# A change to a kernel

A Trainium2 kernel in raw Bass. Each change is traced through the code before it is run; then its result is given, and at the end why.

## The inputs

From the reference program:

~~~python
kernel_name = 'mk_adaln_d1_jaxref_r8_4765b1'
~~~

The reference program's inputs, by name, type and shape:

~~~text
L0_attn_hidden_states: float32 [8, 256, 256]
L0_attn_Wq: float32 [256, 32, 64]
L0_attn_bq: float32 [32, 64]
L0_attn_Wk: float32 [256, 8, 64]
L0_attn_bk: float32 [8, 64]
L0_attn_Wv: float32 [256, 8, 64]
L0_attn_bv: float32 [8, 64]
L0_attn_Wo: float32 [32, 64, 256]
L0_attn_bo: float32 [256]
L0_attn_sinks: float32 [32]
L0_ffn_gate_w: float32 [256, 64]
L0_ffn_bias: float32 [64]
L0_ffn_w_gate: float32 [64, 256, 96]
L0_ffn_w_up: float32 [64, 256, 96]
L0_ffn_w_down: float32 [64, 96, 256]
L0_ffn_ws_gate: float32 [256, 96]
L0_ffn_ws_up: float32 [256, 96]
L0_ffn_ws_down: float32 [96, 256]
L0_c: float32 [8, 256]
L0_wmod: float32 [256, 1536]
~~~

## The kernel

This version passes the check below. Parts that the changes do not touch are left out, as marked.

~~~python
from contextlib import ExitStack
import numpy as np
import concourse.bass as bass
from concourse import mybir
F32, F32R, BF16, U32, I32 = (mybir.dt.float32, mybir.dt.float32r, mybir.dt.bfloat16,
                             mybir.dt.uint32, mybir.dt.int32)
ALU = mybir.AluOpType
ACT = mybir.ActivationFunctionType
AX = mybir.AxisListType
P = 128
B, S, M = 8, 256, 256
H, HKV, D = 32, 8, 64
R = H // HKV
NT = S // P
KM = M // P
QW = R * D
RW = QW + D
GW = RW + D
# ... lines 19 to 21 left out
E, K, F = 64, 6, 96
G, KG = 8, 4
CAP = 2 * (2 * 128 * K // E)
SLOTS = E * CAP
ROUTE_SCALE = 2.5
BIG = 1.0e30
NX = E + 2 * F
SEED = 0x5F3759DF
assert HKV == 8 and NT == 2 and KM == 2 and R == 4
class Tickets:
    def __init__(self):
        self.seq = 0
        self.count = [0, 0]
# ... lines 35 to 39 left out
        at = self.seq
# ... lines 41 to 45 left out
        self.count = [c + (MID_ROUNDS - 1) * self.per for c in self.count]
# ... lines 47 to 91 left out
def build(nc, t):
    xbuf = nc.dram_tensor("expert_rows_in", [SLOTS, M], F32, kind="Internal").ap()
    ybuf = nc.dram_tensor("expert_rows_out", [SLOTS, M], F32, kind="Internal").ap()
    mod_dram = nc.dram_tensor("modulation", [B, 6, M], F32, kind="Internal").ap()
    with ExitStack() as ctx:
        def sb(name, shape, dt=F32, c=ctx):
            return c.enter_context(nc.sbuf_tensor(name, shape, dt))
# ... lines 99 to 101 left out
        slot_weight = sb("slot_weight", [P, B * NT, K])
        w = dict(
            gate=[], up=[], down=[],
            loaded=[ctx.enter_context(nc.semaphore(f"weights_in{i}")) for i in range(RING)])
        for r in range(PREFETCHED):
            place_weights(sb, w, r)
        with ExitStack() as c:
            def sa(name, shape, dt=F32):
                return sb(name, shape, dt, c)
            k = dict(
                x=x, ident=ident, slot_index=slot_index, slot_weight=slot_weight,
                w_hi=sa("w_hi", [P, KM, HKV, GW], F32R), w_lo=sa("w_lo", [P, KM, HKV, GW], F32R),
                wo=sa("wo", [P, H * D // P, M]),
                bias=sa("bias", [P, HKV, GW]), bo=sa("bo", [P, M]),
                cos=sa("cos", [P, NT, D]), sin=sa("sin", [P, NT, D]),
                ident_r=sa("ident_r", [P, P], F32R), ident_b=sa("ident_b", [P, P], BF16),
                ones_b=sa("ones_b", [P, P], BF16), tri_b=sa("tri_b", [P, P], BF16),
                mask_b=sa("mask_b", [P, NT, P], BF16),
                sink=sa("sink", [P, HKV, R]), neg_sink=sa("neg_sink", [P, HKV, R]),
                w_router=sa("w_router", [P, KM, NX]), w_sdown=sa("w_sdown", [F, M]),
                r_bias=sa("r_bias", [P, E]), slot_base=sa("slot_base", [P, E]),
# ... lines 123 to 130 stand in the diff
def wait_alone(eng, semaphore, value, met):
    if not isinstance(value, int):
# ... lines 133 to 139 stand in the diff
        def sem(name):
            return c.enter_context(nc.semaphore(name))
        w_raw = sb("w_raw", [P, HKV, KM, GW])
        cond = sb("cond", [B, M])
        cond_e = sb("cond_e", [B, M])
        cond_s = sb("cond_s", [B, M])
        cond_t = sb("cond_t", [P, KM, B])
        w_mod = sb("w_mod", [P, KM, 6 * M])
# ... lines 148 to 154 stand in the diff
        tri = sb("tri", [P, P])
        mask = sb("mask", [P, NT, P])
        std = sb("std", [P, B * NT])
# ... lines 158 to 170 stand in the diff
            sp.dma_start(k["ident"][:], t["ident"]).then_inc(small_in, 16)
            sp.dma_start(w_mod[:], t["wmod"].rearrange("(k p) n -> p k n", p=P)).then_inc(mod_in, 16)
# ... lines 173 to 213 stand in the diff
            def link(ins):
                link_count[0] += 1
                ins.then_inc(cond_step, 1)
# ... lines 217 to 221 left out
            link(nc.vector.tensor_tensor(cond_s[:], cond_e[:], cond[:], ALU.mult))
            dve.wait_ge(cond_turned, 1)
            nc.vector.tensor_copy(cond_t[:], ps_t[:]).then_inc(cond_copied, 1)
            dve.wait_ge(x_in, 16)
# ... lines 226 to 232 stand in the diff
                                  ps_m[:].rearrange("b a m -> b (a m)")).then_inc(mod_step, 1)
            dve.wait_ge(mod_step, 1)
            scales = mod[:].rearrange("b (l a) m -> b l a m", l=2)[:, :, 1]
            gates = mod[:].rearrange("b (l a) m -> b l a m", l=2)[:, :, 2]
            nc.vector.tensor_scalar_add(scales, scales, 1.0).then_inc(mod_step, 1)
            nc.vector.tensor_scalar(sign[:], gates, 0.0, 2.0, ALU.is_ge, ALU.mult).then_inc(mod_step, 1)
            nc.vector.scalar_tensor_tensor(size[:], gates, -1.0, gates, ALU.mult, ALU.max).then_inc(mod_step, 1)
# ... lines 240 to 243 left out
            nc.vector.tensor_tensor(gates, size[:], sign[:], ALU.mult).then_inc(mod_step, 2)
            dve.wait_ge(stat_step, 2 * B * NT)
# ... lines 246 to 248 left out
            link(nc.vector.tensor_tensor(nwt[:], rstd[:], rstd[:], ALU.mult))
            link(nc.vector.tensor_scalar_add(std[:], mv[:, :, 1], EPS))
            link(nc.vector.tensor_tensor(nwt[:], nwt[:], std[:], ALU.mult))
            link(nc.vector.tensor_scalar(nwt[:], nwt[:], -0.5, 1.5, ALU.mult, ALU.add))
            link(nc.vector.tensor_tensor(rstd[:], rstd[:], nwt[:], ALU.mult))
            link(nc.vector.scalar_tensor_tensor(nmr[:], mv[:, :, 0], -1.0, rstd[:], ALU.mult, ALU.mult))
            dve.wait_ge(const_in, 16 * N_CONST)
            nc.vector.tensor_scalar_mul(k["neg_sink"][:], k["sink"][:], -1.0).then_inc(neg_done, 1)
            nc.vector.tensor_copy(k["ident_r"][:], k["ident"][:]).then_inc(idr_done, 1)
            nc.vector.tensor_copy(k["ident_b"][:], k["ident"][:]).then_inc(idr_done, 1)
# ... lines 259 to 265 stand in the diff
        def _(pe):
            pe.wait_ge(small_in, 32)
            pe.wait_ge(cond_step, 3)
# ... lines 269 to 272 left out
            pe.wait_ge(mod_in, 16)
            for n in range(3):
                for m in range(KM):
# ... lines 276 to 282 stand in the diff
        def sb(name, shape, dt=F32):
            return c.enter_context(nc.sbuf_tensor(name, shape, dt))
        def psum(name, shape):
# ... lines 286 to 292 stand in the diff
        qk_raw = sb("qk_raw", [P, NT, RW])
        v = sb("v", [P, 4, NT, D + 1])
        rope_a = sb("rope_a", [P, NT, RW])
# ... lines 296 to 311 left out
        st2 = sb("st2", [P, NT, 6])
        mv2 = sb("mv2", [P, NT, 2])
        var2 = sb("var2", [P, NT])
# ... lines 315 to 321 stand in the diff
        sg = sb("sg", [P, NT, E + F])
        hs = sb("hs", [P, NT, F])
        hs_t = sb("hs_t", [F, S])
        shared = sb("shared", [P, NT, M])
        sbias = sb("sbias", [P, NT, E])
# ... lines 327 to 332 left out
        cand = sb("cand", [P, NT, E])
        etop = sb("etop", [P, NT, 8])
        erep = sb("erep", [P, NT, E])
        sel = sb("sel", [P, NT, E], BF16)
        taken = sb("taken", [P, E], BF16)
        wsum = sb("wsum", [P, NT])
        weight = sb("weight", [P, NT, E])
        pos = sb("pos", [P, NT, E])
# ... lines 341 to 347 stand in the diff
        tb = [psum(f"tb{i}", [P, 512]) for i in range(2)]
        sc = [psum(f"sc{i}", [P, 2, S]) for i in range(2)]
        po = [psum(f"po{i}", [P, 512]) for i in range(NT)]
        op = psum("op", [P, NT, M])
        mod_a_in, mod_b_in, gate_a_in = sem("mod_a_in"), sem("mod_b_in"), sem("gate_a_in")
        preset, h_scaled, h_mult, h_ready, ht_hi_done, ht_ready = (
            sem(n) for n in ("preset", "h_scaled", "h_mult", "h_ready", "ht_hi_done", "ht_ready"))
        proj_done, proj_read, v_read, sin_done, cos_done, roped, qk_hi_done, qk_lo_done, key_again_done = (
            sem(n) for n in ("proj_done", "proj_read", "v_read", "sin_done", "cos_done", "roped", "qk_hi_done", "qk_lo_done", "key_again_done"))
        filled = [sem(f"filled{i}") for i in range(2)]
        drained = [sem(f"drained{i}") for i in range(2)]
        scores_done, row_max_done, neg_max_done, sink_arg_done, probs_done, sink_exp_done = (
            sem(n) for n in ("scores_done", "row_max_done", "neg_max_done", "sink_arg_done", "probs_done", "sink_exp_done"))
        pv_done, denom_done, heads_done, op_done = (sem(n) for n in ("pv_done", "denom_done", "heads_done", "op_done"))
        attn_read, attn_gated, x1_done, norm_step, seed_done, h2_scaled, h2_mult, h2_done = (
            sem(n) for n in ("attn_read", "attn_gated", "x1_done", "norm_step", "seed_done", "h2_scaled", "h2_mult", "h2_done"))
        sg_exp, rs_copied, sg_step, hs_step, shared_gated, x_done = (
            sem(n) for n in ("sg_exp", "rs_copied", "sg_step", "hs_step", "shared_gated", "x_done"))
        route_step, sel_done, pos_copied, scattered, index_done = (
            sem(n) for n in ("route_step", "sel_done", "pos_copied", "scattered", "index_done"))
        block = c.enter_context(nc.Block())
        def rounds(eng, step, start, end):
# ... lines 370 to 372 left out
            for b, section in enumerate(("first", "second")):
                for l in range(HKV):
                    step(section, l, b, b * HKV + AHEAD + l, l)
# ... lines 376 to 394 left out
        def wait_apart(eng, semaphore, value):
            wait_alone(eng, semaphore, value, preset)
        @block.sync
        def _(sp):
            def load_a(b):
                sp.dma_start(mod_a[:], mod_dram[bass.ds(b, 1), 0:2].to_broadcast((P, 2, M))).then_inc(mod_a_in, 16)
            def load_gate(b):
                sp.dma_start(gate_a[:], mod_dram[bass.ds(b, 1), 2:3].to_broadcast((P, 1, M))).then_inc(gate_a_in, 16)
            def load_b(b):
                sp.dma_start(mod_b[:], mod_dram[bass.ds(b, 1), 3:6].to_broadcast((P, 3, M))).then_inc(mod_b_in, 16)
            def step(section, tag, b, n, l):
                if l == 0:
                    if section != "last":
                        sp.wait_ge(h_ready, 2 * b + 2)
                        load_a(b + 1)
                    if section != "first":
                        sp.wait_ge(x1_done, b)
                    load_gate(b)
                    if not isinstance(b, int) or b > 1:
                        sp.wait_ge(shared_gated, b - 1)
                    if section != "first":
                        load_b(b - 1)
            def end():
# ... lines 418 to 424 stand in the diff
        @block.gpsimd
# ... lines 426 to 432 stand in the diff
                nc.gpsimd.tensor_tensor(h_norm[:], h_norm[:], mod_a[:, 0:1].to_broadcast((P, NT, M)), ALU.add)\
                    .then_inc(h_ready, 2)
            def rope_cos(n, i):
                pool.wait_ge(proj_read, 2 * n + i + 1)
                if not (isinstance(n, int) and n == 0):
                    pool.wait_ge(key_again_done, n)
                nc.gpsimd.tensor_tensor(rope_a[:, i].rearrange("p (h d) -> p h d", d=D),
                                        qk_raw[:, i].rearrange("p (h d) -> p h d", d=D),
                                        k["cos"][:, i:i + 1].to_broadcast((P, R + 1, D)), ALU.mult).then_inc(cos_done, 1)
            def rope_add(n, i):
                pool.wait_ge(cos_done, 2 * n + i + 1)
                pool.wait_ge(sin_done, 2 * n + i + 1)
                nc.gpsimd.tensor_tensor(rope_a[:, i], rope_a[:, i], rope_b[:, i], ALU.add).then_inc(roped, 1)
            def rope_lo(n, par, i):
                pool.wait_ge(qk_hi_done, 2 * n + i + 1)
                full = rope_a[:, i].rearrange("p (h d) -> p h d", d=D)
                split(nc.gpsimd, qk_split[:, par, i, 0:2 * R + 1:2], qk_split[:, par, i, 1:2 * R + 2:2], full)\
                    .then_inc(qk_lo_done, 1)
            def residual(b):
                pool.wait_ge(attn_read, b + 1)
                pool.wait_ge(gate_a_in, 16 * (b + 1))
                nc.gpsimd.tensor_tensor(attn[:], attn[:], gate_a[:].to_broadcast((P, NT, M)), ALU.mult)\
                    .then_inc(attn_gated, 1)
                wait_apart(pool, attn_gated, b + 1)
                xb = x[:, bass.ds(b * NT, NT)]
                nc.gpsimd.tensor_tensor(xb, xb, attn[:], ALU.add).then_inc(x1_done, 1)
            def norm2_modulate(b):
                pool.wait_ge(h2_scaled, 2 * b + 2)
                pool.wait_ge(mod_b_in, 16 * (b + 1))
                nc.gpsimd.tensor_tensor(h2[:], h2[:], mod_b[:, 1:2].to_broadcast((P, NT, M)), ALU.mult)\
                    .then_inc(h2_mult, 1)
                pool.wait_ge(h2_mult, b + 1)
                nc.gpsimd.tensor_tensor(h2[:], h2[:], mod_b[:, 0:1].to_broadcast((P, NT, M)), ALU.add)\
                    .then_inc(h2_done, 1)
            def shared_act(b):
                pool.wait_ge(sg_step, 3 * b + 3)
                pool.wait_ge(rs_copied, b + 1)
                nc.gpsimd.tensor_tensor(hs[:], sg[:, :, E:], rs[:, :, E:E + F], ALU.mult).then_inc(hs_step, 1)
                pool.wait_ge(hs_step, 2 * b + 1)
                nc.gpsimd.tensor_tensor(hs[:], hs[:], rs[:, :, E + F:], ALU.mult).then_inc(hs_step, 1)
            def add_shared(b):
                wait_apart(pool, shared_gated, b + 1)
                xb = x[:, bass.ds(b * NT, NT)]
# ... lines 476 to 481 stand in the diff
                        h2[:, i], None, bounds_check=SLOTS - 1, oob_is_err=False).then_inc(scattered, 16)
            pairs = [(i, j) for i in range(NT) for j in range(K)]
            def step(section, tag, b, n, l):
# ... lines 485 to 492 left out
                if ffn and l == 7:
                    scatter(b - 1, pairs[10:])
# ... lines 495 to 502 left out
                if ffn and l == 5:
                    scatter(b - 1, pairs[:5])
                if ffn and l == 6:
                    scatter(b - 1, pairs[5:10])
# ... lines 507 to 517 left out
            def end():
# ... lines 519 to 522 left out
                pool.wait_ge(scattered, 16 * NT * K * B)
            rounds(pool, step, start, end)
        @block.scalar
        def _(act):
            def copy_out(section, name, b, dst, width=512, rows=P):
                bank = await_full(act, section, name, b)
                nc.scalar.activation(dst, tb[bank][0:rows, 0:width], ACT.Copy).then_inc(drained[bank], 1)
            def norm_scale(b):
                if not isinstance(b, int) or b > 0:
                    act.wait_ge(ht_ready, b)
                for i in range(NT):
                    nc.scalar.activation(h_norm[:, i], x[:, bass.ds(b * NT + i, 1)], ACT.Identity,
                                         bias=k["nmr"][:, bass.ds(b * NT + i, 1)],
                                         scale=k["rstd"][:, bass.ds(b * NT + i, 1)]).then_inc(h_scaled, 1)
# ... lines 537 to 540 left out
            def qk_high(n, par, i):
# ... lines 542 to 545 left out
                nc.scalar.activation(qk_split[:, par, i, 0:2 * R + 1:2], rope_a[:, i].rearrange("p (h d) -> p h d", d=D),
                                     ACT.Copy).then_inc(qk_hi_done, 1)
# ... lines 548 to 566 left out
            def norm2_scale(b):
                act.wait_ge(norm_step, NORM_STEPS * (b + 1))
                if not isinstance(b, int) or b > 0:
                    act.wait_ge(scattered, 16 * NT * K * b)
# ... lines 571 to 573 left out
            def router_out(section, b, fb):
                bank = await_full(act, section, "RS", b)
                full = tb[bank][:, :].rearrange("p (i n) -> p i n", i=NT)
                nc.scalar.activation(sg[:], full[:, :, 0:E + F], ACT.Exp, scale=-1.0).then_inc(sg_exp, 1)
                nc.scalar.activation(rs[:], full, ACT.Copy).then_inc(rs_copied, 1)
# ... lines 579 to 637 left out
        def _(dve):
            def copy_out(section, name, b, dst, width=512):
                bank = await_full(dve, section, name, b)
                nc.vector.tensor_copy(dst, tb[bank][:, 0:width]).then_inc(drained[bank], 1)
# ... lines 642 to 656 left out
            def rope_sin(n, i):
# ... lines 658 to 662 left out
                sn = k["sin"][:, i:i + 1].rearrange("p o (e d) -> p o e d", e=2).to_broadcast((P, R + 1, 2, D // 2))
                nc.vector.tensor_tensor(b2, q2, sn, ALU.mult).then_inc(sin_done, 1)
            def row_maxima(n, par, i, pair):
                dve.wait_ge(scores_done, 2 * (2 * n + i) + pair + 1)
                nc.vector.tensor_reduce(row_max[:, par, i, 2 * pair:2 * pair + 2], sc[pair][:], AX.X, ALU.max)\
                    .then_inc(row_max_done, 1)
            def negate_maxima(n, g, par, i):
                dve.wait_ge(row_max_done, 2 * (2 * n + i) + 2)
                nc.vector.scalar_tensor_tensor(neg_max[:, par, i], row_max[:, par, i], -1.0,
                                               k["neg_sink"][:, g], ALU.mult, ALU.min).then_inc(neg_max_done, 1)
            def sink_exponents(n, g, par):
                dve.wait_ge(neg_max_done, 2 * n + 2)
                nc.vector.tensor_tensor(sink_arg[:, par], neg_max[:, par],
                                        k["sink"][:, g:g + 1].to_broadcast((P, NT, R)), ALU.add)\
                    .then_inc(sink_arg_done, 1)
            def normalise(n, par, i):
# ... lines 679 to 681 left out
                d = denom[:, i].unsqueeze(2)
                nc.vector.tensor_tensor(d, full[:, :, D:D + 1], sink_exp[:, par, i].unsqueeze(2), ALU.add)\
                    .then_inc(denom_done, 1)
                dve.wait_ge(denom_done, 2 * (2 * n + i) + 1)
                nc.vector.reciprocal(denom[:, i], denom[:, i]).then_inc(denom_done, 1)
                dve.wait_ge(denom_done, 2 * (2 * n + i) + 2)
                nc.vector.tensor_tensor(heads[:, par, i].rearrange("p (h d) -> p h d", d=D), full[:, :, 0:D],
# ... lines 689 to 694 stand in the diff
                    .then_inc(attn_read, 1)
            class Chain:
                def __init__(self, semaphore, total):
                    self.semaphore, self.total, self.done = semaphore, total, 0
                def __call__(self, fb, *instructions):
                    for ins in instructions:
                        ins.then_inc(self.semaphore, 1)
                        self.done += 1
                    wait_apart(dve, self.semaphore, self.total * fb + self.done)
                    if self.done == self.total:
                        self.done = 0
            norm, pick = Chain(norm_step, NORM_STEPS), Chain(route_step, ROUTE_STEPS)
            two = range(NT)
            def norm2_stats(b):
                dve.wait_ge(x1_done, b + 1)
                if not isinstance(b, int) or b > 0:
                    dve.wait_ge(h2_scaled, 2 * b)
                norm(b, *[nc.vector.bn_stats(st2[:, i], x[:, bass.ds(b * NT + i, 1)]) for i in two])
                norm(b, *[nc.vector.bn_aggr(mv2[:, i], st2[:, i]) for i in two])
            def norm2_guess(b):
                norm(b, nc.vector.tensor_scalar_add(var2[:], mv2[:, :, 1], EPS))
                norm(b, nc.vector.tensor_scalar(z2[:].bitcast(I32), var2[:].bitcast(I32), 1, None,
                                                ALU.logical_shift_right))
                norm(b, nc.vector.tensor_scalar(y2[:].bitcast(I32), z2[:].bitcast(I32), -1.0, float(SEED),
                                                ALU.mult, ALU.add))
            def norm2_newton(b):
                norm(b, nc.vector.tensor_tensor(z2[:], y2[:], y2[:], ALU.mult))
                norm(b, nc.vector.scalar_tensor_tensor(z2[:], z2[:], -0.5, var2[:], ALU.mult, ALU.mult))
# ... lines 723 to 725 left out
            def sigmoid_scores(b):
# ... lines 727 to 729 left out
                nc.vector.reciprocal(sg[:, :, 0:E], sg[:, :, 0:E]).then_inc(sg_step, 1)
                dve.wait_ge(sg_step, 3 * b + 2)
            def sigmoid_gate(b):
                nc.vector.reciprocal(sg[:, :, E:], sg[:, :, E:]).then_inc(sg_step, 1)
# ... lines 734 to 741 left out
                pick(fb, nc.vector.tensor_tensor(sbias[:], sg[:, :, 0:E], k["r_bias"][:].unsqueeze(1).to_broadcast((P, NT, E)), ALU.add))
# ... lines 743 to 753 left out
            def route_experts(fb):
                pick(fb, *[nc.vector.max(etop[:, i], cand[:, i]) for i in two])
                pick(fb, nc.vector.memset(etop[:, :, K:], -BIG))
                pick(fb, *[nc.vector.match_replace(erep[:, i], etop[:, i], cand[:, i], -2.0 * BIG) for i in two])
                pick(fb, nc.vector.tensor_tensor(erep[:], erep[:], cand[:], ALU.not_equal))
                pick(fb, nc.vector.tensor_tensor(each(sel), each(erep), gmask[:].unsqueeze(3).to_broadcast(full), ALU.mult))
                dve.sem_inc(sel_done, 1)
            def route_weights(fb):
                pick(fb, nc.vector.tensor_tensor(weight[:], sg[:, :, 0:E], sel[:], ALU.mult))
                pick(fb, nc.vector.tensor_reduce(wsum[:], weight[:], AX.X, ALU.add))
                pick(fb, nc.vector.reciprocal(wsum[:], wsum[:]))
                pick(fb, nc.vector.scalar_tensor_tensor(weight[:], weight[:], ROUTE_SCALE,
                                                        wsum[:].unsqueeze(2).to_broadcast((P, NT, E)), ALU.mult, ALU.mult))
            def route_slots(fb):
                dve.wait_ge(pos_copied, fb + 1)
                pick(fb, nc.vector.scalar_tensor_tensor(valid[:], pos[:], float(CAP), sel[:], ALU.is_lt, ALU.mult),
                     nc.vector.tensor_tensor(key[:], pos[:], k["slot_base"][:].unsqueeze(1).to_broadcast((P, NT, E)), ALU.add),
                     nc.vector.tensor_tensor(taken[:], taken[:], sel[:, 0], ALU.add))
                pick(fb, nc.vector.tensor_tensor(key[:], key[:], valid[:], ALU.mult),
                     nc.vector.tensor_tensor(weight[:], weight[:], valid[:], ALU.mult),
                     nc.vector.tensor_tensor(taken[:], taken[:], sel[:, 1], ALU.add))
                pick(fb, *[nc.vector.max(ktop[:, i], key[:, i]) for i in two])
            def route_index(fb):
                if not isinstance(fb, int) or fb > 0:
                    dve.wait_ge(scattered, 16 * NT * K * fb)
                pick(fb, nc.vector.tensor_scalar(kmiss[:], ktop[:], 0.0, 1.0e6, ALU.is_equal, ALU.mult))
                pick(fb, nc.vector.scalar_tensor_tensor(kmiss[:], ktop[:], -1.0, kmiss[:], ALU.add, ALU.add))
                pick(fb, nc.vector.tensor_copy(scatter_index[:], kmiss[:]),
                     nc.vector.tensor_copy(k["slot_index"][:, bass.ds(fb * NT, NT)], kmiss[:]))
# ... lines 783 to 793 stand in the diff
                    dve.wait_ge(x_done, fb)
                nc.vector.tensor_tensor(shared[:], tb[bank][:, :].rearrange("p (i m) -> p i m", i=NT),
                                        mod_b[:, 2:3].to_broadcast((P, NT, M)), ALU.mult).then_inc(shared_gated, 1)
                dve.wait_ge(shared_gated, fb + 1)
                dve.sem_inc(drained[bank], 1)
            def ffn_part(section, b, l, at):
                fb = b - 1
                if (l, at) == (0, 0):
# ... lines 802 to 804 left out
                if (l, at) == (0, 1):
                    norm2_newton(fb)
                if (l, at) == (0, 2):
                    norm2_newton(fb)
                    norm2_shift(fb)
                if (l, at) == (2, 1):
                    sigmoid_scores(fb)
                    release_rs(section, b, fb)
                if (l, at) == (2, 2):
                    sigmoid_gate(fb)
                if (l, at) == (3, 0):
                    route_bests(fb)
                    route_groups(fb)
                if (l, at) == (4, 0):
                    route_candidates(fb)
                    route_experts(fb)
                if (l, at) == (4, 1):
                    route_weights(fb)
                if (l, at) == (5, 0):
                    route_slots(fb)
                    route_index(fb)
                if (l, at) == (5, 1):
                    shared_out(section, b, fb)
# ... lines 828 to 835 stand in the diff
                if exists(n + 2):
                    add_bias(n + 2, group_of(l, n, 2), group_of(l, n, 2) % 4, 0)
                if exists(n):
# ... lines 839 to 878 left out
            def end():
# ... lines 880 to 892 left out
                route_weights(fb)
                route_slots(fb)
# ... lines 895 to 901 stand in the diff
        def _(pe):
            def claim(section, name, b):
# ... lines 904 to 915 left out
            def project(nb, n, g, i):
                pe.wait_ge(ht_ready, nb + 1)
                if not (isinstance(n, int) and n == 0 and i == 0):
# ... lines 919 to 921 left out
                terms = [(a, w, m) for m in range(KM) for a, w in
                         ((ht_hi, k["w_hi"]), (ht_hi, k["w_lo"]), (ht_lo, k["w_hi"]))]
# ... lines 924 to 969 left out
            def values(section, names, b, n, quad, i):
# ... lines 971 to 973 left out
                if not (isinstance(n, int) and n == 0):
# ... lines 975 to 981 left out
            def turn_heads(section, name, b, n, par):
# ... lines 983 to 986 left out
                        last = nc.tensor.transpose(tb[bank][:, m * S + i * P:m * S + (i + 1) * P],
                                                   heads[:, par, i, m * P:(m + 1) * P], ident[:])
# ... lines 989 to 994 stand in the diff
                    for m in range(QW // P):
                        last = nc.tensor.matmul(op[:, i], heads_t[:, m, i * P:(i + 1) * P],
                                                k["wo"][:, g * (QW // P) + m],
                                                start=(g == 0 and i == 0 and m == 0),
                                                stop=(g == HKV - 1 and m == QW // P - 1), skip_group_check=True)
                last.then_inc(op_done, 1)
            def turn_norm2(section, b, fb):
# ... lines 1002 to 1005 left out
                        last = nc.tensor.transpose(tb[bank][:, m * S + i * P:m * S + (i + 1) * P],
                                                   h2[:, i, m * P:(m + 1) * P], ident[:])
# ... lines 1008 to 1013 stand in the diff
                        last = nc.tensor.matmul(tb[bank][:, i * NX:(i + 1) * NX], h2_t[:, m, i * P:(i + 1) * P],
                                                k["w_router"][:, m], start=(m == 0), stop=(m == KM - 1))
# ... lines 1016 to 1022 left out
            def positions(section, b, fb):
                pe.wait_ge(sel_done, fb + 1)
                bank = claim(section, "POS", b)
                for i in range(NT):
                    out = tb[bank][:, i * E:(i + 1) * E]
# ... lines 1028 to 1032 left out
            def shared_down(section, b):
                await_drained(pe, section, "HST", b)
                bank = claim(section, "SD", b)
                for i in range(NT):
                    last = nc.tensor.matmul(tb[bank][:, i * M:(i + 1) * M], hs_t[:, i * P:(i + 1) * P],
                                            k["w_sdown"][:], start=True, stop=True)
# ... lines 1039 to 1105 left out
                turn_shared("end", 0, B - 1)
                positions("end", 0, B - 1)
                shared_down("end", 0)
# ... lines 1109 to 1115 stand in the diff
NCHUNK = E // CHUNK
HALF = CS // 2
WEIGHT_LOADS = 3
# ... lines 1119 to 1123 left out
def load_weights(sp, t, w, a, r):
    e = bass.ds(a * CHUNK, CHUNK)
    sp.dma_start(w["gate"][r][:], t["w_gate"].rearrange("e (p k) f -> p e (k f)", k=KM)[:, e]).then_inc(w["loaded"][r], 16)
    sp.dma_start(w["up"][r][:], t["w_up"].rearrange("e (p k) f -> p e (k f)", k=KM)[:, e]).then_inc(w["loaded"][r], 16)
    sp.dma_start(w["down"][r][:], t["w_down"].rearrange("e f m -> f e m")[:, e]).then_inc(w["loaded"][r], 16)
def experts(nc, t, w, x, ident, slot_index, slot_weight, xbuf, ybuf, mod_dram):
    with ExitStack() as c:
        def sb(name, shape, dt=F32):
            return c.enter_context(nc.sbuf_tensor(name, shape, dt))
        def sem(name):
            return c.enter_context(nc.semaphore(name))
# ... lines 1135 to 1141 left out
        has_slot = sb("has_slot", [P, B * NT, K], BF16)
        ones = sb("ones", [P, 1], BF16)
        any_slot = sb("any_slot", [1, B * NT, K])
        n_gathers = sb("n_gathers", [1, B * NT])
        n_gathers_i = sb("n_gathers_i", [1, B * NT], I32)
        arrived = sb("arrived", [1, B // 2, 2])
        n_arrivals = sb("n_arrivals", [1, B // 2, 2], I32)
        gathered = sb("gathered", [P, 2, NT, K, M])
# ... lines 1150 to 1157 left out
        rows_in = [sem(f"rows_in{i}") for i in range(RING)]
        turned, turned_out, hidden_done, exp_done, act_step, hid_done, down_done = (
            sem(n) for n in ("turned", "turned_out", "hidden_done", "exp_done", "act_step", "hid_done", "down_done"))
        out_act, out_dve, stored = sem("out_act"), sem("out_dve"), [sem(f"stored{i}") for i in range(2)]
        flagged, counted, count_step = sem("flagged"), sem("counted"), sem("count_step")
        gate_in, cleared, picked, sum_step, result_done = (
            sem(n) for n in ("gate_in", "cleared", "picked", "sum_step", "result_done"))
        gathered_in, written, summed = ([sem(f"{n}{i}") for i in range(2)] for n in ("gathered_in", "written", "summed"))
# ... lines 1166 to 1181 left out
        def _(sp):
            def load_rows(a, r):
                sp.dma_start(rows[:, r], x_rows[:, bass.ds(a, 1)]).then_inc(rows_in[r], 16)
            def refill(a, r):
                if exists(a + RING):
                    sp.wait_ge(down_done, 2 * a + 2)
# ... lines 1188 to 1193 left out
            sp.dma_start(gate[:], mod_dram[:, 5].unsqueeze(0).to_broadcast((P, B, M))).then_inc(gate_in, 16)
            chunks(sp, refill)
            out = t["out"].rearrange("(t p) m -> p t m", p=P)
            with sp.Fori(0, B // 2) as i:
                for par in range(2):
                    b = i * 2 + par
                    sp.wait_ge(result_done, b + 1)
                    sp.dma_start(out[:, bass.ds(b * NT, NT)], result[:, par]).then_inc(written[par], 16)
            for par in range(2):
                sp.wait_ge(written[par], 16 * B // 2)
        @block.tensor
        def _(pe):
# ... lines 1206 to 1208 left out
            def turn_rows(a, r):
                pe.wait_ge(rows_in[r], 16 * (a // RING + 1) if isinstance(a, int) else 16 * ((a - r) // RING + 1))
                if not is_first(a, 2):
                    pe.wait_ge(turned_out, a - 1)
                for m in range(KM):
                    for h in range(2):
                        src = rows[:, r, h].rearrange("s (p k) -> s k p", k=KM)[:, m]
# ... lines 1216 to 1218 left out
            def gate_up(a, r):
                par = r % 2
                pe.wait_ge(w["loaded"][r], 16 * WEIGHT_LOADS * (a // RING + 1) if isinstance(a, int)
# ... lines 1222 to 1233 left out
            def down(a, r):
# ... lines 1235 to 1239 left out
                elif a == 1:
                    pe.wait_ge(count_step, 1)
# ... lines 1242 to 1259 left out
        def _(act):
            def rows_out(a, r):
# ... lines 1262 to 1264 left out
                nc.scalar.activation(rows_t[:, r % 2].rearrange("p k s -> p (k s)"), pt[r % 2][:, 0:KM * CS],
                                     ACT.Copy).then_inc(turned_out, 1)
# ... lines 1267 to 1271 left out
            def out_half(a, r):
# ... lines 1273 to 1276 left out
                nc.scalar.activation(out_rows[:, par, 0:2].rearrange("s e m -> s (e m)"), pd[2 * par][0:CAP, :],
                                     ACT.Copy).then_inc(out_act, 1)
            def store(a, r):
                act.wait_ge(out_act, a + 1)
                act.wait_ge(out_dve, a + 1)
                act.dma_start(y_rows[:, bass.ds(a * CHUNK, CHUNK)], out_rows[:, r % 2]).then_inc(stored[r % 2], 16)
# ... lines 1283 to 1292 left out
            chunks(act, step)
        @block.vector
# ... lines 1295 to 1308 stand in the diff
                                    n_gathers[:].rearrange("o (b n) -> o b n", n=NT), AX.X, ALU.add).then_inc(count_step, 1)
            for i in range(1, B // 2):
                dve.wait_ge(count_step, 4 + i)
                nc.vector.tensor_tensor(arrived[:, i], arrived[:, i], arrived[:, i - 1], ALU.add).then_inc(count_step, 1)
            dve.wait_ge(count_step, 4 + B // 2)
            nc.vector.tensor_scalar_mul(n_arrivals[:], arrived[:], 16.0).then_inc(count_step, 1)
            dve.wait_ge(count_step, 5 + B // 2)
            def hidden(a, r):
# ... lines 1317 to 1322 left out
                nc.vector.tensor_tensor(ex[:, par], ex[:, par], pg[par][0:F, 0:CS], ALU.mult).then_inc(act_step, 1)
                dve.wait_ge(act_step, 3 * a + 3)
                nc.vector.tensor_tensor(hid[:, par], ex[:, par], pg[par][0:F, CS:2 * CS], ALU.mult)\
# ... lines 1326 to 1339 left out
            def combine(b, par, i):
                nc.vector.tensor_copy(wts[:, par], slot_weight[:, bass.ds(b * NT, NT)]).then_inc(sum_step, 1)
                dve.wait_ge(sum_step, STEPS * b + 1)
                arrivals = dve.value_load(n_arrivals[0:1, bass.ds(i, 1), par], min_val=16, max_val=16 * NT * K * B)
                dve.wait_ge(gathered_in[par], arrivals)
                for j in range(K):
                    for n in range(NT):
                        out, g, wt = total[:, par, n], gathered[:, par, n, j], wts[:, par, n, j:j + 1]
                        if j == 0:
                            ins = nc.vector.tensor_scalar(out, g, wt, None, ALU.mult)
                        else:
                            dve.wait_ge(sum_step, STEPS * b + 1 + NT * (j - 1) + n + 1)
                            ins = nc.vector.scalar_tensor_tensor(out, g, wt, out, ALU.mult, ALU.add)
                        ins.then_inc(sum_step, 1)
                dve.wait_ge(sum_step, STEPS * b + 1 + NT * K)
                dve.sem_inc(summed[par], 1)
                nc.vector.tensor_tensor(total[:, par], total[:, par], gate[:, bass.ds(b, 1)].to_broadcast((P, NT, M)),
                                        ALU.mult).then_inc(sum_step, 1)
                dve.wait_ge(sum_step, STEPS * (b + 1))
                if not isinstance(i, int):
                    dve.wait_ge(written[par], 16 * i)
                nc.vector.tensor_tensor(result[:, par], total[:, par], x[:, bass.ds(b * NT, NT)], ALU.add)\
                    .then_inc(result_done, 1)
            for par in range(2):
                combine(par, par, 0)
            with dve.Fori(1, B // 2) as i:
                for par in range(2):
# ... lines 1367 to 1372 stand in the diff
                pool.wait_ge(stored[par], 16 * NCHUNK // 2)
            def gather_rows(par, n, j):
                nc.gpsimd.indirect_dma_start(
                    gathered[:, par, n, j], None, ybuf,
                    bass.IndirectOffsetOnAxis(ap=index[:, par, n, j:j + 1], axis=0),
                    bounds_check=SLOTS - 1, oob_is_err=False).then_inc(gathered_in[par], 16)
            def gather(b, par, i):
                if not isinstance(i, int):
                    pool.wait_ge(summed[par], i)
# ... lines 1382 to 1390 stand in the diff
                gather(par, par, 0)
            with pool.Fori(1, B // 2) as i:
                for par in range(2):
                    gather(i * 2 + par, par, i)
def constants():
# ... lines 1396 to 1403 left out
    return {
        "cos": tiles(np.concatenate([cos, cos], 1)), "sin": tiles(np.concatenate([-sin, sin], 1)),
        "ident": np.eye(P, dtype=np.float32), "tri": (i < j).astype(np.float32), "mask": mask.astype(np.float32),
        "slot_base": (np.arange(E) * CAP + 1).astype(np.float32)[None, :],
    }
def kernel(**inputs):
# ... lines 1410 to 1413 left out
    wq = turn(a["L0_attn_Wq"]).reshape(M, HKV, QW)
    wk, wv = turn(a["L0_attn_Wk"]), a["L0_attn_Wv"]
    bq = turn(a["L0_attn_bq"]).reshape(HKV, QW)
# ... lines 1417 to 1439 left out
~~~

## The check

Each version is built for the chip and then run in the instruction-level simulator with its race detector on. The run must end, and the outputs must be finite and agree with the reference within bounds. A version can fail by a data race, a semaphore race, a deadlock, NaN or inf, wrong values, a read of memory that it has not written, or a refusal by the build. The simulator fills memory that was never written with NaN and refuses most reads of bytes that still belong to an earlier tile.

## Change 1, to the kernel above

~~~diff
--- before.py
+++ after.py
@@ -123,8 +123,11 @@
                 mean=sa("mean", [P, B * NT]), rstd=sa("rstd", [P, B * NT]),
                 nmr=sa("nmr", [P, B * NT]),
             )
-            setup(nc, t, k, xbuf, mod_dram)
-            attention(nc, t, k, w, xbuf, mod_dram)
+            late = {n: c.enter_context(nc.semaphore(n)) for n in ("wo_in", "zero_out", "ffn_in", "first_mod_in")}
+            zero = sa("zero", [P, M])
+            k["mod_a"] = sa("mod_a", [P, 2, M])
+            setup(nc, t, k, late, zero, xbuf, mod_dram)
+            attention(nc, t, k, w, late, xbuf, mod_dram)
         experts(nc, t, w, x, ident, slot_index, slot_weight, xbuf, ybuf, mod_dram)
 def split(dve_or_pool, hi, lo, full):
     return dve_or_pool.tensor_tensor(lo, full, hi.bitcast(F32), ALU.subtract)
@@ -133,7 +136,7 @@
         value = eng.to_reg(value)
     eng.wait_ge(met, 1)
     eng.wait_ge(semaphore, value)
-def setup(nc, t, k, xbuf, mod_dram):
+def setup(nc, t, k, late, zero, xbuf, mod_dram):
     with ExitStack() as c:
         def sb(name, shape, dt=F32):
             return c.enter_context(nc.sbuf_tensor(name, shape, dt))
@@ -148,7 +151,6 @@
         mod = sb("mod", [B, 6, M])
         sign = sb("sign", [B, 2, M])
         size = sb("size", [B, 2, M])
-        zero = sb("zero", [P, M])
         stats = sb("stats", [P, B * NT, 6])
         mv = sb("mv", [P, B * NT, 2])
         eps = sb("eps", [P, 1])
@@ -158,13 +160,15 @@
         nwt = sb("nwt", [P, B * NT])
         ps_t = c.enter_context(nc.psum_tensor("ps_cond", [P, KM, B], F32))
         ps_m = c.enter_context(nc.psum_tensor("ps_mod", [B, 3, 512], F32))
-        small_in, x_in, mod_in, w_in, wo_in = (sem(n) for n in ("small_in", "x_in", "mod_in", "w_in", "wo_in"))
-        const_in, zeroed, zero_out = sem("const_in"), sem("zeroed"), sem("zero_out")
+        small_in, x_in, mod_in = (sem(n) for n in ("small_in", "x_in", "mod_in"))
+        w_in = [sem(f"w_in{g}") for g in range(HKV)]
+        const_in, zeroed = sem("const_in"), sem("zeroed")
         cond_exp, cond_step, cond_turned, cond_copied = (sem(n) for n in ("cond_exp", "cond_step", "cond_turned", "cond_copied"))
         mod_done, mod_step, mod_out, hi_done, lo_done = (sem(n) for n in ("mod_done", "mod_step", "mod_out", "hi_done", "lo_done"))
         stat_step, std_done, eps_set, neg_done, idr_done = (sem(n) for n in ("stat_step", "std_done", "eps_set", "neg_done", "idr_done"))
         block = c.enter_context(nc.Block())
-        N_CONST = 11
+        N_CONST = 5
+        DVE_LO = 3
         @block.sync
         def _(sp):
             sp.dma_start(cond[:], t["c"]).then_inc(small_in, 16)
@@ -173,41 +177,46 @@
             sp.dma_start(k["x"][:], t["x"].rearrange("(t p) m -> p t m", p=P)).then_inc(x_in, 16)
             for name, dst, src in (
                 ("bias", k["bias"][:].rearrange("p g w -> p (g w)"), t["bias"].to_broadcast((P, HKV * GW))),
-                ("bo", k["bo"][:], t["bo"].to_broadcast((P, M))),
                 ("cos", k["cos"][:], t["cos"]), ("sin", k["sin"][:], t["sin"]),
                 ("tri", tri[:], t["tri"]), ("mask", mask[:], t["mask"]),
                 ("sink", k["sink"][:].rearrange("p g r -> p (g r)"), t["sinks"].to_broadcast((P, H))),
-                ("w_router", k["w_router"][:], t["w_router"].rearrange("(k p) n -> p k n", p=P)),
-                ("w_sdown", k["w_sdown"][:], t["ws_down"]),
-                ("r_bias", k["r_bias"][:], t["r_bias"].to_broadcast((P, E))),
-                ("slot_base", k["slot_base"][:], t["slot_base"].to_broadcast((P, E))),
             ):
                 sp.dma_start(dst, src).then_inc(const_in, 16)
-            sp.dma_start(k["wo"][:], t["wo"].rearrange("(d p) m -> p d m", p=P)).then_inc(wo_in, 16)
-            sp.wait_ge(zeroed, 1)
-            sp.dma_start(xbuf.rearrange("(p n) m -> p n m", p=P),
-                         zero[:].unsqueeze(1).to_broadcast((P, SLOTS // P, M))).then_inc(zero_out, 16)
             sp.wait_ge(mod_step, 8)
             sp.dma_start(mod_dram, mod[:]).then_inc(mod_out, 16)
             sp.wait_ge(mod_out, 16)
-            sp.wait_ge(zero_out, 16)
-            sp.wait_ge(wo_in, 16)
+            sp.dma_start(k["mod_a"][:], mod_dram[0:1, 0:2].to_broadcast((P, 2, M))).then_inc(late["first_mod_in"], 16)
+            sp.dma_start(k["wo"][:], t["wo"].rearrange("(d p) m -> p d m", p=P)).then_inc(late["wo_in"], 16)
+            for dst, src in (
+                (k["bo"][:], t["bo"].to_broadcast((P, M))),
+                (k["w_router"][:], t["w_router"].rearrange("(k p) n -> p k n", p=P)),
+                (k["w_sdown"][:], t["ws_down"]),
+                (k["r_bias"][:], t["r_bias"].to_broadcast((P, E))),
+                (k["slot_base"][:], t["slot_base"].to_broadcast((P, E))),
+            ):
+                sp.dma_start(dst, src).then_inc(late["ffn_in"], 16)
+            sp.wait_ge(zeroed, 1)
+            sp.dma_start(xbuf.rearrange("(p n) m -> p n m", p=P),
+                         zero[:].unsqueeze(1).to_broadcast((P, SLOTS // P, M))).then_inc(late["zero_out"], 16)
             sp.wait_ge(const_in, 16 * N_CONST)
         @block.gpsimd
         def _(pool):
             pool.memset(zero[:], 0.0).then_inc(zeroed, 1)
+            for g in range(DVE_LO, HKV):
+                pool.wait_ge(hi_done, g + 1)
+                split(nc.gpsimd, k["w_hi"][:, :, g], k["w_lo"][:, :, g], w_raw[:, g]).then_inc(lo_done, 1)
         @block.scalar
         def _(act):
-            for g in range(HKV):
-                act.dma_start(w_raw[:, g], t["wqkv"][g].rearrange("(k p) w -> p k w", p=P)).then_inc(w_in, 16)
             act.wait_ge(small_in, 32)
             nc.scalar.activation(cond_e[:], cond[:], ACT.Exp, scale=-1.0).then_inc(cond_exp, 1)
+            for g in range(HKV):
+                act.dma_start(w_raw[:, g], t["wqkv"][g].rearrange("(k p) w -> p k w", p=P)).then_inc(w_in[g], 16)
+            for g in range(HKV):
+                act.wait_ge(w_in[g], 16)
+                nc.scalar.activation(k["w_hi"][:, :, g], w_raw[:, g], ACT.Copy).then_inc(hi_done, 1)
             act.wait_ge(stat_step, 2 * B * NT)
             act.wait_ge(eps_set, 1)
             nc.scalar.activation(std[:], mv[:, :, 1], ACT.Sqrt, bias=eps[:]).then_inc(std_done, 1)
-            act.wait_ge(w_in, 16 * HKV)
-            for g in range(HKV):
-                nc.scalar.activation(k["w_hi"][:, :, g], w_raw[:, g], ACT.Copy).then_inc(hi_done, 1)
         @block.vector
         def _(dve):
             link_count = [0]
@@ -226,7 +235,7 @@
             for i in range(B * NT):
                 nc.vector.bn_stats(stats[:, i], k["x"][:, i]).then_inc(stat_step, 1)
             for i in range(B * NT):
-                dve.wait_ge(stat_step, i + B * NT)
+                dve.wait_ge(stat_step, i + 1)
                 nc.vector.bn_aggr(mv[:, i], stats[:, i]).then_inc(stat_step, 1)
             dve.wait_ge(mod_done, 1)
             nc.vector.tensor_copy(mod[:].rearrange("b a m -> b (a m)"),
@@ -259,7 +268,7 @@
             nc.vector.tensor_copy(k["tri_b"][:], tri[:]).then_inc(idr_done, 1)
             nc.vector.tensor_copy(k["mask_b"][:], mask[:]).then_inc(idr_done, 1)
             nc.vector.memset(k["ones_b"][:], 1.0).then_inc(idr_done, 1)
-            for g in range(HKV):
+            for g in range(DVE_LO):
                 dve.wait_ge(hi_done, g + 1)
                 split(nc.vector, k["w_hi"][:, :, g], k["w_lo"][:, :, g], w_raw[:, g]).then_inc(lo_done, 1)
         @block.tensor
@@ -276,7 +285,7 @@
                     last = nc.tensor.matmul(ps_m[:, n], cond_t[:, m], w_mod[:, m, n * 512:(n + 1) * 512],
                                             start=(m == 0), stop=(m == KM - 1))
             last.then_inc(mod_done, 1)
-def attention(nc, t, k, w, xbuf, mod_dram):
+def attention(nc, t, k, w, late, xbuf, mod_dram):
     x, ident = k["x"], k["ident"]
     tickets = Tickets()
     with ExitStack() as c:
@@ -286,7 +295,7 @@
             return c.enter_context(nc.psum_tensor(name, shape, F32))
         def sem(name):
             return c.enter_context(nc.semaphore(name))
-        mod_a = sb("mod_a", [P, 2, M])
+        mod_a = k["mod_a"]
         h_norm = sb("h_norm", [P, NT, M])
         ht_hi = sb("ht_hi", [P, KM, S], F32R)
         ht_lo = sb("ht_lo", [P, KM, S], F32R)
@@ -315,7 +324,6 @@
         y2 = sb("y2", [P, NT])
         z2 = sb("z2", [P, NT])
         nmr2 = sb("nmr2", [P, NT])
-        magic = sb("magic", [P, NT], I32)
         h2 = sb("h2", [P, NT, M])
         h2_t = sb("h2_t", [P, KM, S])
         rs = sb("rs", [P, NT, NX])
@@ -341,7 +349,7 @@
         valid = sb("valid", [P, NT, E])
         key = sb("key", [P, NT, E])
         ktop = sb("ktop", [P, NT, 8])
-        match = sb("match", [P, NT, K, E])
+        match = sb("match", [P, K, E])
         kmiss = sb("kmiss", [P, NT, 8])
         scatter_index = sb("scatter_index", [P, NT, 8], U32)
         pj = psum("pj", [P, 512])
@@ -418,7 +426,6 @@
                 sp.wait_ge(shared_gated, B - 1)
                 load_b(B - 1)
             def start():
-                load_a(0)
                 for r in range(PREFETCHED):
                     load_weights(sp, t, w, r, r)
             rounds(sp, step, start, end)
@@ -426,7 +433,10 @@
         def _(pool):
             def norm_modulate(b):
                 pool.wait_ge(h_scaled, 2 * b + 2)
-                pool.wait_ge(mod_a_in, 16 * (b + 1))
+                if isinstance(b, int) and b == 0:
+                    pool.wait_ge(late["first_mod_in"], 16)
+                else:
+                    pool.wait_ge(mod_a_in, 16 * b)
                 nc.gpsimd.tensor_tensor(h_norm[:], h_norm[:], mod_a[:, 1:2].to_broadcast((P, NT, M)), ALU.mult)\
                     .then_inc(h_mult, 1)
                 pool.wait_ge(h_mult, b + 1)
@@ -476,6 +486,8 @@
                 nc.gpsimd.tensor_tensor(xb, xb, shared[:], ALU.add).then_inc(x_done, 1)
             def scatter(b, pairs):
                 wait_apart(pool, index_done, b + 1)
+                if isinstance(b, int) and b == 0 and pairs[0] == (0, 0):
+                    pool.wait_ge(late["zero_out"], 16)
                 for i, j in pairs:
                     nc.gpsimd.indirect_dma_start(
                         xbuf, bass.IndirectOffsetOnAxis(ap=scatter_index[:, i, j:j + 1], axis=0),
@@ -689,6 +701,8 @@
                                         d.to_broadcast((P, R, D)), ALU.mult).then_inc(heads_done, 1)
             def attention_out(b):
                 dve.wait_ge(op_done, HKV * (b + 1))
+                if isinstance(b, int) and b == 0:
+                    dve.wait_ge(late["ffn_in"], 16 * 5)
                 if not isinstance(b, int) or b > 0:
                     dve.wait_ge(x1_done, b)
                 nc.vector.tensor_tensor(attn[:], op[:], k["bo"][:].unsqueeze(1).to_broadcast((P, NT, M)), ALU.add)\
@@ -783,11 +797,11 @@
                 dve.sem_inc(index_done, 1)
             def route_match(fb, i):
                 wide = (P, K, E)
-                pick(fb, nc.vector.tensor_tensor(match[:, i], key[:, i:i + 1].to_broadcast(wide),
+                pick(fb, nc.vector.tensor_tensor(match[:], key[:, i:i + 1].to_broadcast(wide),
                                                  ktop[:, i, 0:K].unsqueeze(2).to_broadcast(wide), ALU.is_equal))
-                pick(fb, nc.vector.tensor_tensor(match[:, i], match[:, i], weight[:, i:i + 1].to_broadcast(wide), ALU.mult))
-            def route_pairs(fb):
-                pick(fb, nc.vector.tensor_reduce(k["slot_weight"][:, bass.ds(fb * NT, NT)], match[:], AX.X, ALU.add))
+                pick(fb, nc.vector.tensor_tensor(match[:], match[:], weight[:, i:i + 1].to_broadcast(wide), ALU.mult))
+                pick(fb, nc.vector.tensor_reduce(k["slot_weight"][:, bass.ds(fb * NT + i, 1)], match[:].unsqueeze(1),
+                                                 AX.X, ALU.add))
             def shared_out(section, b, fb):
                 bank = await_full(dve, section, "SD", b)
                 if not isinstance(fb, int) or fb > 0:
@@ -828,8 +842,6 @@
                 if (l, at) == (6, 0):
                     for i in two:
                         route_match(fb, i)
-                if (l, at) == (6, 1):
-                    route_pairs(fb)
             def step(section, tag, b, n, l):
                 par = n_par(l, n)
                 ffn = l is not None and section != "first"
@@ -895,7 +907,6 @@
                 route_index(fb)
                 for i in two:
                     route_match(fb, i)
-                route_pairs(fb)
                 shared_out("end", 0, fb)
             rounds(dve, step, start, end)
         @block.tensor
@@ -989,6 +1000,8 @@
                 last.then_inc(filled[bank], 1)
             def project_out(section, name, b, n, g, nb):
                 await_drained(pe, section, name, b)
+                if isinstance(n, int) and n == 0:
+                    pe.wait_ge(late["wo_in"], 16)
                 if g == 0 and not (isinstance(nb, int) and nb == 0):
                     pe.wait_ge(attn_read, nb)
                 for i in range(NT):
@@ -1008,6 +1021,8 @@
                 last.then_inc(filled[bank], 1)
             def router(section, b):
                 await_drained(pe, section, "H2T", b)
+                if section == "second":
+                    pe.wait_ge(late["ffn_in"], 16 * 5)
                 bank = claim(section, "RS", b)
                 for i in range(NT):
                     for m in range(KM):
@@ -1109,7 +1124,7 @@
             rounds(pe, step, start, end)
 NORM_STEPS = 2 * NT + 3 + 3 * 3 + 1
 ROUTE_STEPS = (1 + NT * G) + (1 + NT + 1 + NT) + (1 + 2 + 1) + (NT + 1 + NT + 1 + 1) + 4 \
-    + (3 + 3 + NT) + (1 + 1 + 2) + 2 * NT + 1
+    + (3 + 3 + NT) + (1 + 1 + 2) + 3 * NT
 CHUNK = 4
 CS = CHUNK * CAP
 RING = 4
@@ -1295,14 +1310,13 @@
         def _(dve):
             nc.vector.memset(ones[:], 1.0).then_inc(flagged, 1)
             nc.vector.tensor_scalar(has_slot[:], slot_index[:, :, 0:K], float(SLOTS), None, ALU.is_lt).then_inc(flagged, 1)
-            nc.vector.memset(gathered[:], 0.0).then_inc(cleared, 1)
             dve.wait_ge(counted, 1)
             nc.vector.tensor_scalar(any_slot[:].rearrange("o n k -> o (n k)"), pd[3][0:1, 0:B * NT * K], 0.0, None,
                                     ALU.is_gt).then_inc(count_step, 1)
             dve.wait_ge(count_step, 1)
             nc.vector.tensor_reduce(n_gathers[:], any_slot[:], AX.X, ALU.add).then_inc(count_step, 1)
             dve.wait_ge(count_step, 2)
-            nc.vector.tensor_scalar_max(n_gathers[:], n_gathers[:], 1.0).then_inc(count_step, 1)
+            nc.vector.tensor_scalar_max(n_gathers[:, 0:2 * NT], n_gathers[:, 0:2 * NT], 1.0).then_inc(count_step, 1)
             dve.wait_ge(count_step, 3)
             nc.vector.tensor_copy(n_gathers_i[:], n_gathers[:]).then_inc(count_step, 1)
             nc.vector.tensor_reduce(arrived[:].rearrange("o i p -> o (i p)"),
@@ -1367,6 +1381,7 @@
                     combine(i * 2 + par, par, i)
         @block.gpsimd
         def _(pool):
+            nc.gpsimd.memset(gathered[:], 0.0).then_inc(cleared, 1)
             pool.wait_ge(cleared, 1)
             pool.wait_ge(count_step, 4)
             for par in range(2):
@@ -1382,9 +1397,10 @@
                 nc.gpsimd.tensor_copy(index[:, par], slot_index[:, bass.ds(b * NT, NT)]).then_inc(picked, 1)
                 wait_alone(pool, picked, b + 1, cleared)
                 for n in range(NT):
-                    count = pool.value_load(n_gathers_i[0:1, bass.ds(b * NT + n, 1)], min_val=1, max_val=K)
-                    gather_rows(par, n, 0)
-                    for j in range(1, K):
+                    count = pool.value_load(n_gathers_i[0:1, bass.ds(b * NT + n, 1)], min_val=0, max_val=K)
+                    if isinstance(i, int):
+                        gather_rows(par, n, 0)
+                    for j in range(1 if isinstance(i, int) else 0, K):
                         with pool.If(count > j):
                             gather_rows(par, n, j)
             for par in range(2):
~~~

### Trace

**Step 1. The hunks, in order.**
- `build`: four semaphores in `late`; `zero` and `k["mod_a"]` move to the scope shared by setup and attention.
- `setup` semaphores: `w_in` becomes eight; `wo_in` and `zero_out` move to `late`; `N_CONST` 11 → 5; `DVE_LO = 3`.
- Sync queue: the constant list is cut; `mod_a`, `wo`, an `ffn_in` list of DMAs and the zeroing of `xbuf` are issued after the modulation store.
- Pool takes `w_lo` groups 3..7; Activation waits per group and does `Sqrt` last.
- Vector: `bn_aggr` waits `i + 1`; it splits groups 0..2.
- Attention: `mod_a` reused, `magic` dropped, `match` halved, `load_a(0)` dropped, new waits on the `late` semaphores.
- `route_match` takes over the reduction; `ROUTE_STEPS` changes.
- Experts: the clear of `gathered` moves to Pool; the minimum of one gather holds for the first `2 * NT` tiles only.

**Step 2. The constants' count.** Lines kept in the list: `bias`; `cos`, `sin`; `tri`, `mask`; `sink`. Counted per tuple: bias 1, cos 2, sin 3, tri 4, mask 5, sink 6. The old list was these six plus `bo`, `w_router`, `w_sdown`, `r_bias`, `slot_base`: 11, equal to the old `N_CONST`. Five left, so six remain, but the new line is `N_CONST = 5`.

Each DMA does `.then_inc(const_in, 16)`, so the final value is 96. Both printed waits ask for 80: `sp.wait_ge(const_in, 16 * N_CONST)` and `dve.wait_ge(const_in, 16 * N_CONST)`. Neither hangs, since 96 passes 80. What does 80 prove? All six are issued from sync back to back with no wait between them, so all are in flight at once.

The Trainium skill's DMA page says that completion is not FIFO per issuing engine, and that when DMAs in flight share one semaphore a threshold can be met by a later one's engine completions while an earlier one has not landed. So 80 can be filled by any mixture out of 96: the five without `sink`, the five without `bias`, or partial counts of all six. No earlier wait on the Vector engine closes this for all six: `x_in` and `mod_step` name other transfers, and neither names `sink`.

**Step 3. What is read behind that wait.** The next instruction is `tensor_scalar_mul(k["neg_sink"][:], k["sink"][:], -1.0)`. It reads `sink`, the sixth DMA. Even if the queue were taken as finishing in order, 80 would be reached by the first five, and `sink` would stand unordered. `tri` and `mask` are then copied to `tri_b` and `mask_b`. Is there a second wait that would cover them? The sync wait has the same value, so the block's end does not cover the sixth transfer either. The fault is thus a wait that different increments can meet, with an unordered read of `sink` directly after it.

**Step 4. The other shared counter.** `ffn_in`: `bo`, `w_router`, `w_sdown`, `r_bias`, `slot_base` are five, and the waits are `16 * 5`: full. Vector reads `bo` in `attention_out(0)` after its wait, and `r_bias` and `slot_base` come later on that queue. PE waits in `router("second")` before `w_router`, and `shared_down` follows. `w_in[g]` now has one DMA per semaphore and waits 16, which is a full count.

**Step 5. Setup order.** Does the store of `mod` still finish before `mod` is released? `sp.wait_ge(mod_out, 16)` precedes the `mod_a` load, which reads `mod_dram`. `zero` outlives setup, and its DMA is met by `pool.wait_ge(late["zero_out"], 16)` at `pairs[0] == (0, 0)`, which is `scatter(0, pairs[:5])` at l 5 in the second section; pairs 5 to 9 and the rest follow on Pool. `wo` is awaited at n 0 before its matmul.

`bn_aggr` at i = 0 waits 1, at i = 7 waits 8, at i = 15 waits 16. Only Vector increments `stat_step`, in queue order, so stats i is complete. The final total 32 is unchanged.

`lo_done` now has two incrementers, 3 on Vector and 5 on Pool; no printed line waits on it. The Pool split reads `w_hi` and `w_raw` after `hi_done >= g + 1`, g 3..7. Activation copies depend only on `w_in[g]`, so `Sqrt` after them makes no cycle.

**Step 6. `mod_a` counts.** `load_a(b + 1)` at round b follows `h_ready >= 2b + 2`. Load for b = 1 brings `mod_a_in` to 16 and the reader waits `16 * 1`; b = 7 waits 112 after seven loads. b = 0 uses `first_mod_in`. The counts agree.

**Step 7. Routing.** Per i there are three increments: 3 * NT = 6, against the old 2 * NT + 1 = 5; the formula follows. `match` is reused by i = 1 after `pick` has waited on the reduction for i = 0. The output `[P, 1, K]` fits `[P, 1, K, E]` reduced over X.

**Step 8. Experts.** Pool clears `gathered`, then `pool.wait_ge(cleared, 1)` stands before any gather. Vector reads `gathered` only after `gathered_in[par]`, whose gathers follow the clear. Tiles of b 0 and 1 are columns 0..3, so `n_gathers[:, 0:2 * NT]` matches the unconditional gather when `i` is an int. For later i, a count of 0 skips all six, and the arrivals total uses the same counts. Unfetched places hold zeros or old finite rows with weight 0. This closes.

**Step 9. Weighing.** The one fault found is `N_CONST = 5` against six increments on `const_in`. It is present on every schedule as an ambiguous wait, and is met in setup, before attention. The detector meets the wait itself first, at Vector or sync, as a semaphore race; the data race on `sink` is the neighbouring reading, if it credits in-order completion. The forecast is a failure by semaphore race, with a data race second.

Verdict before the run: it fails with a semaphore race (chance of passing: 4 in 100).

### Result

The version failed with a semaphore race.

~~~text
SemaphoreRace: SP (I-234) waits for semaphore $119 const_in >= 80, which can be met by SP (I-56) (incremented it to 16), SP (I-57) (incremented it to 32), SP (I-58) (incremented it to 48), SP (I-59) (incremented it to 64), SP (I-60) (incremented it to 80) and also by SP (I-57) (incremented it to 32), SP (I-58) (incremented it to 48), SP (I-59) (incremented it to 64), SP (I-60) (incremented it to 80), SP (I-61) (incremented it to 96): on hardware the wait may pass after either.
~~~

## Trying a fix

Steps 2 and 3 found this fault. The message's `SP (I-56)` to `SP (I-61)` are the six constant loads. The wait for `const_in >= 80` at `SP (I-234)` is `16 * N_CONST` with `N_CONST = 5`. The repair must count all six, reaching 96, in both waits.

~~~diff
--- before.py
+++ after.py
@@ -168,5 +168,5 @@
         stat_step, std_done, eps_set, neg_done, idr_done = (sem(n) for n in ("stat_step", "std_done", "eps_set", "neg_done", "idr_done"))
         block = c.enter_context(nc.Block())
-        N_CONST = 5
+        N_CONST = 6
         DVE_LO = 3
         @block.sync
~~~

Both waits now ask for 96, the full total of `const_in`, so no subset of the loads can meet them, and `sink`, `tri` and `mask` have landed before they are read. Neither can hang, since six loads bring 96. No space is added. The remaining risk is a fault hidden behind this one, in the moved `late` waits, the routing counts or the gathers; steps 4 to 8 close those on the printed lines. Chance of passing: 89 in 100.

The patched version passed the check.

The pass confirms that a full count of 96 clears the race and that the new total of six loads does not hang; it does not show what a chip does, since the patched version was not run on one. The patch cures the fault, adds no order beyond the needed wait and gives up no part of the change. Both printed waits take their value from `N_CONST`, so one line mends both. The text before the run said that steps 4 to 8 close the other risks on the printed lines; that was too strong, since steps 5 and 6 also rest on an order of rounds that is partly left out.

## Why change 1 failed

The rule comes from the message, and the Trainium skill's DMA page supports it: completion is not FIFO per issuing engine, and only the full increment shows that all the data landed. Before the change, eleven list entries matched `N_CONST = 11`, so both waits asked for the full total. On a chip the Vector wait could pass with `sink` or another constant not yet landed, so stale bytes could be read; this is possible by the skill page, not run.

The trace in hindsight. Steps 2 and 3 decided it, and their arithmetic holds. Step 2 wrongly calls what `mod_step` names a transfer: the printed lines increment it from Vector instructions, so it still says nothing about the constants. Step 9 left open whether Vector or sync would be named; the message names the sync queue. The pass of the patched version shows that the remaining `late` waits, `mod_a` counts, routing and expert changes met no failure in the simulator. Step 6 relied on the printed load lines and on the rounds' order, part of which is left out; step 5's order of scatters rested partly on left-out lines as well.

To carry over. When DMAs are added to or removed from a list that shares one semaphore, recount the entries, tuple by tuple, against the constant in every wait. A wait below the full total does not show which transfers landed, unless each increment that it leaves out is ordered after the wait or after the increments that it counts.
